# A change to a kernel

A Trainium2 kernel in Tile. Each change is traced through the code before it is run; then its result is given, and at the end why.

## The inputs

The reference program's inputs, by name, type and shape:

~~~text
r_user_embedding: float32 [1024, 128]
r_item_historical_embedding: float32 [1024, 100, 128]
r_item_embedding: float32 [1024, 128]
r_mask: int32 [1024, 100]
r_sequential_length: int32 [1024]
L0_rec_gru_Wih: float32 [384, 128]
L0_rec_gru_Whh: float32 [384, 128]
L0_rec_gru_bih: float32 [384]
L0_rec_gru_bhh: float32 [384]
L0_rec_att_W0: float32 [80, 512]
L0_rec_att_b0: float32 [80]
L0_rec_att_W1: float32 [40, 80]
L0_rec_att_b1: float32 [40]
L0_rec_att_W2: float32 [1, 40]
L0_rec_att_b2: float32 [1]
L0_rec_aug_Wr: float32 [128, 256]
L0_rec_aug_br: float32 [128]
L0_rec_aug_Wu: float32 [128, 256]
L0_rec_aug_bu: float32 [128]
L0_rec_aug_Wh: float32 [128, 256]
L0_rec_aug_bh: float32 [128]
L0_rec_ph_W0: float32 [200, 640]
L0_rec_ph_b0: float32 [200]
L0_rec_ph_W1: float32 [80, 200]
L0_rec_ph_b1: float32 [80]
L0_rec_ph_W2: float32 [1, 80]
L0_rec_ph_b2: float32 [1]
~~~

## The kernel

This version passes the check below.

~~~python
from contextlib import ExitStack
import concourse.bass as bass
import concourse.tile as tile
from concourse import mybir
from concourse.bass import ts
from concourse.masks import make_identity
from concourse._compat import with_exitstack
F32 = mybir.dt.float32
BF16 = mybir.dt.bfloat16
I32 = mybir.dt.int32
AF = mybir.ActivationFunctionType
ALU = mybir.AluOpType
AX = mybir.AxisListType
PSUM = bass.MemoryType.PSUM
DRAM = bass.MemoryType.DRAM
P = 128
B = 1024
T = 100
HB = 512
NH = B // HB
NG = B // P
GH = HB // P
A0, A1 = 80, 40
M0, M1 = 200, 80
MC = 100
RB = (0, 64)
RX = (slice(0, 41), slice(64, 105))
F1 = (slice(0, 40), slice(64, 104))
SC = (40, 104)
F0 = (((slice(41, 121), slice(0, 80)),), ((slice(0, 64), slice(0, 64)), (slice(105, 121), slice(64, 80))))
RK = 121
ENDS = ((*range(8, 89, 8), 92, 96, 98, T), (*range(4, 93, 8), 96, 98, T))
G = 4
NQ = T // G
AHEAD = 2
FULL = [HB] * NQ
TOP, FALL = 556, 21
RAGGED = [min(HB, TOP - FALL * q) for q in range(NQ)]
@with_exitstack
def kernel_body(ctx: ExitStack, tc: tile.TileContext, a: dict, out: bass.AP):
    nc = tc.nc
    const = ctx.enter_context(tc.tile_pool(name="const", bufs=1))
    dram = ctx.enter_context(tc.tile_pool(name="dram", bufs=1, space=DRAM))
    keys_d = [dram.tile([B, G * P], F32, name=f"keys_d{q}") for q in range(NQ)]
    mask_d = dram.tile([T, B], BF16, name="mask_d")
    inv_d = dram.tile([B, 1], I32, name="inv_d")
    over_d = dram.tile([1, 1], I32, name="over_d")
    att_d = [dram.tile([T, HB], F32, name=f"att_d{i}") for i in range(NH)]
    rlen_d = dram.tile([NG, P], F32, name="rlen_d")
    part_d = dram.tile([B, M0], F32, name="part_d")
    def load(name, shape, src=None, dt=F32):
        t = const.tile(shape, dt, name=name)
        nc.sync.dma_start(out=t, in_=a[name] if src is None else src)
        return t
    ident = const.tile([P, P], F32, name="ident")
    item = const.tile([P, B], F32, name="item")
    hist = const.tile([P, B], F32, name="hist")
    pooled = const.tile([P, NG, P], F32, name="pooled")
    alive = const.tile([P, NG, T], F32, name="alive")
    idx = const.tile([P, GH, NH], I32, name="idx")
    h3 = [const.tile([P, HB], F32, name=f"h3_{i}") for i in range(NH)]
    mid = ctx.enter_context(tc.tile_pool(name="mid", bufs=2))
    later = {}
    def gather(dst, src, g, i):
        nc.gpsimd.indirect_dma_start(
            out=dst,
            out_offset=None,
            in_=src,
            in_offset=bass.IndirectOffsetOnAxis(ap=idx[:, g, i : i + 1], axis=0),
        )
    rows = {}
    def load_rows(q, i, widths):
        r = mid.tile([P, GH, G * P], F32, tag="once", name="rows") if q == 0 else (
            rows["pool"].tile([P, GH, G * P], F32, name="rows")
        )
        for g in range(-(-widths[q] // P)):
            gather(r[:, g, :], keys_d[q], g, i)
        rows[q, i] = r
    def gru_phase(pools):
        wih = const.tile([P, 3, P], F32, name="wih")
        nc.sync.dma_start(out=wih, in_=a["wih"])
        xp = pools.enter_context(tc.tile_pool(name="xp", bufs=8))
        x_first = xp.tile([P, HB], F32, name="x")
        nc.sync.dma_start(out=x_first, in_=a["hist_x"][0][:, :HB])
        bih = load("bih", [P, 3])
        bhh = load("bhh", [P, 3])
        x_second = xp.tile([P, HB], F32, name="x")
        nc.sync.dma_start(out=x_second, in_=a["hist_x"][0][:, HB:])
        whh = load("whh", [P, 3, P])
        pre = pools.enter_context(tc.tile_pool(name="pre", bufs=1))
        nc.sync.dma_start(out=item, in_=a["item"])
        w0 = load("w0", [P, 4, A0])
        make_identity(nc, ident)
        brz = const.tile([P, 2], F32, name="brz")
        nc.vector.tensor_add(brz, bih[:, 0:2], bhh[:, 0:2])
        wk, wkq, wq, w12, bm = [], [], [], [], []
        bx = const.tile([P, 1], F32, name="bx")
        for i in range(NH):
            for l, n in ((wk, "wk"), (wkq, "wkq"), (wq, "wq")):
                l.append(const.tile([P, P], F32, name=f"{n}{i}"))
                nc.gpsimd.memset(l[i], 0.0)
            w12.append(const.tile([P, A1 + 1], F32, name=f"w12_{i}"))
            nc.gpsimd.memset(w12[i], 0.0)
            bm.append(const.tile([P, 1], F32, name=f"bm{i}"))
            nc.gpsimd.memset(bm[i], 0.0)
            for f, s in F0[i]:
                nc.vector.tensor_add(wk[i][:, f], w0[:, 0, s], w0[:, 2, s])
                nc.vector.tensor_copy(wkq[i][:, f], w0[:, 3, s])
                nc.vector.tensor_sub(wq[i][:, f], w0[:, 1, s], w0[:, 2, s])
                nc.sync.dma_start(out=w12[i][f, :A1], in_=a["w1"][s, :])
                nc.sync.dma_start(out=bm[i][f, :], in_=a["b0"][s, :])
            nc.sync.dma_start(out=w12[i][F1[i], A1:], in_=a["w2"])
            nc.sync.dma_start(out=bx[F1[i], :], in_=a["b1"])
            nc.sync.dma_start(
                out=bx[SC[i] : SC[i] + 1, :], in_=a["b2"].partition_broadcast(1)
            )
        nc.gpsimd.memset(hist, 0.0)
        q0 = pre.tile([P, B], F32, name="q0")
        hp = pools.enter_context(tc.tile_pool(name="hp", bufs=6))
        wp = pools.enter_context(tc.tile_pool(name="wp", bufs=2))
        sp = pools.enter_context(tc.tile_pool(name="sp", bufs=2))
        kp = pools.enter_context(tc.tile_pool(name="kp", bufs=8))
        ps = pools.enter_context(tc.tile_pool(name="ps", bufs=6, space=PSUM))
        pa = pools.enter_context(tc.tile_pool(name="pa", bufs=2, space=PSUM))
        for i in range(NH):
            pq = pa.tile([P, HB], F32, tag="a", name="pq")
            nc.tensor.matmul(
                pq, lhsT=wq[i], rhs=item[:, ts(i, HB)], start=True, stop=True
            )
            nc.scalar.activation(q0[:, ts(i, HB)], pq, AF.Identity, bias=bm[i])
        def load_later():
            mask_ti = mid.tile([T, B], I32, name="mask_ti", tag="once")
            nc.sync.dma_start(out=mask_ti, in_=a["mask_ti"])
            mask_tb = mid.tile([T, B], BF16, name="mask_tb", tag="once")
            nc.vector.tensor_copy(mask_tb, mask_ti)
            nc.sync.dma_start(out=mask_d, in_=mask_tb)
            yield
            mask_i = mid.tile([P, NG, T], I32, name="mask_i", tag="once")
            nc.sync.dma_start(
                out=mask_i, in_=a["mask"].rearrange("(g p) t -> p g t", p=P)
            )
            on = pre.tile([P, NG, T], F32, name="on")
            nc.vector.tensor_scalar(on, mask_i, 1.0, None, ALU.is_equal)
            later["on"] = on
            yield
            len_i = pre.tile([P, NG], I32, name="len_i")
            nc.sync.dma_start(out=len_i, in_=a["len_i"].rearrange("(g p) -> p g", p=P))
            length = pre.tile([P, NG], F32, name="length")
            nc.vector.tensor_copy(length, len_i)
            step_i = pre.tile([P, T], I32, name="step_i")
            nc.gpsimd.iota(step_i, pattern=[[1, T]], base=0, channel_multiplier=0)
            step = pre.tile([P, T], F32, name="step")
            nc.vector.tensor_copy(step, step_i)
            nc.vector.tensor_tensor(
                out=alive,
                in0=length.unsqueeze(2).to_broadcast([P, NG, T]),
                in1=step.unsqueeze(1).to_broadcast([P, NG, T]),
                op=ALU.is_gt,
            )
            rlen = pre.tile([P, NG], F32, name="rlen")
            nc.vector.reciprocal(rlen, length)
            nc.sync.dma_start(out=rlen_d.rearrange("g p -> p g"), in_=rlen)
            yield
            ones = pre.tile([P, 1], F32, name="ones")
            nc.vector.memset(ones, 1.0)
            count = pa.tile([1, T], F32, tag="a", name="count")
            for g in range(NG):
                nc.tensor.matmul(
                    count, lhsT=ones, rhs=alive[:, g, :], start=g == 0, stop=g == NG - 1
                )
            room_i = pre.tile([1, NQ, G], I32, name="room_i")
            nc.gpsimd.iota(
                room_i, pattern=[[-2 * FALL, NQ], [0, G]], base=2 * TOP, channel_multiplier=0
            )
            room = pre.tile([1, T], F32, name="room")
            nc.vector.tensor_copy(room, room_i.rearrange("o q g -> o (q g)"))
            nc.vector.tensor_scalar_min(room, room, float(B))
            nc.vector.tensor_tensor(out=room, in0=count, in1=room, op=ALU.is_gt)
            over = pre.tile([1, 1], F32, name="over")
            nc.vector.tensor_reduce(over, room, AX.X, ALU.max)
            over_i = pre.tile([1, 1], I32, name="over_i")
            nc.vector.tensor_copy(over_i, over)
            nc.sync.dma_start(out=over_d, in_=over_i)
            yield
            len_r = mid.tile([P, B], I32, name="len_r", tag="once")
            nc.sync.dma_start(out=len_r, in_=a["len_i"].partition_broadcast(P))
            order = mid.tile([P, B], F32, name="order", tag="once")
            nc.vector.tensor_copy(order, len_r)
            yield
            row = mid.tile([P, B], F32, name="row", tag="once")
            nc.gpsimd.iota(
                row,
                pattern=[[1, B]],
                base=0,
                channel_multiplier=0,
                allow_small_or_imprecise_dtypes=True,
            )
            nc.vector.scalar_tensor_tensor(
                out=order, in0=order, scalar=float(B), in1=row, op0=ALU.mult, op1=ALU.subtract
            )
            ids = pre.tile([P, NG], I32, name="ids")
            nc.gpsimd.iota(ids, pattern=[[P, NG]], base=0, channel_multiplier=1)
            own = pre.tile([P, NG], F32, name="own")
            nc.vector.tensor_copy(own, ids)
            nc.vector.scalar_tensor_tensor(
                out=own, in0=length, scalar=float(B), in1=own, op0=ALU.mult, op1=ALU.subtract
            )
            yield
            rank = pre.tile([P, NG], F32, name="rank")
            rank_i = pre.tile([P, NG], I32, name="rank_i")
            for g in range(NG):
                above = mid.tile([P, B], F32, name="above", tag="once")
                nc.vector.tensor_scalar(
                    above, order, own[:, g : g + 1], None, ALU.is_gt
                )
                nc.vector.tensor_reduce(rank[:, g : g + 1], above, AX.X, ALU.add)
                yield
            nc.vector.tensor_copy(rank_i, rank)
            for g in range(NG):
                nc.gpsimd.indirect_dma_start(
                    out=inv_d,
                    out_offset=bass.IndirectOffsetOnAxis(ap=rank_i[:, g : g + 1], axis=0),
                    in_=ids[:, g : g + 1],
                    in_offset=None,
                )
                yield
            ranks = pre.tile([P, HB], F32, name="ranks")
            nc.gpsimd.iota(
                ranks,
                pattern=[[NH, HB]],
                base=0,
                channel_multiplier=0,
                allow_small_or_imprecise_dtypes=True,
            )
            later["ranks"] = ranks
            for i in range(NH):
                r = pre.tile([P, NG], F32, name=f"rank{i}")
                nc.vector.tensor_scalar_add(r, rank, float(-i))
                later[f"rank{i}"] = r
            nc.sync.dma_start(
                out=idx, in_=inv_d.rearrange("(g p i) o -> p g (i o)", p=P, i=NH)
            )
            yield
            for n, shape in (
                ("wr", [P, 2, P]),
                ("wu", [P, 2, P]),
                ("wh", [P, 2, P]),
                ("br", [P, 1]),
                ("bu", [P, 1]),
                ("bh", [P, 1]),
                ("user", [P, B]),
                ("m0", [P, 5, M0]),
                ("c0", [MC, M0 // MC]),
                ("m1", [MC, M0 // MC, M1]),
                ("c1", [M1, 1]),
                ("m2", [M1, 1]),
            ):
                later[n] = load(n, shape)
                yield
            later["c2"] = load("c2", [P, 1], a["c2"].rearrange("a b -> (a b)").partition_broadcast(P))
        class Half:
            def __init__(self, i):
                self.i = i
                self.cols = ts(i, HB)
                self.groups = slice(i * GH, (i + 1) * GH)
                self.h = {}
                self.mv = self.old = None
                self.block = 0
                self.s_b = self.top = self.den = None
                self.stages = []
                self.todo = []
                self.x = {0: x_second if i else x_first}
                self.m = {}
                self.kt = {}
            def load(self, t, again=False):
                if t or again:
                    x = xp.tile([P, HB], F32, name="x")
                    nc.sync.dma_start(out=x, in_=a["hist_x"][t][:, self.cols])
                    self.x[t] = x
            def load_mask(self, t):
                m = xp.tile([P, HB], BF16, name="m")
                nc.sync.dma_start(
                    out=m, in_=mask_d[t, self.cols].partition_broadcast(P)
                )
                self.m[t] = m
            def history(self, t):
                acc = hist[:, self.cols]
                x, m = self.x.pop(t), self.m.pop(t)
                d = wp.tile([P, HB], F32, tag="kw", name="xm")
                nc.gpsimd.tensor_mul(d, x, m)
                nc.gpsimd.tensor_add(acc, acc, d)
            def gru(self, t):
                x = self.x[t]
                h = self.h[t - 1] if t else hist[:, self.cols]
                hn = hp.tile([P, HB], F32, tag="h", name="hn")
                self.h[t] = hn
                def gate(g, parts):
                    p = ps.tile([P, HB], F32, tag="g", name=f"ps{g}")
                    for j, (w, v) in enumerate(parts):
                        nc.tensor.matmul(
                            p,
                            lhsT=w[:, g, :],
                            rhs=v,
                            start=(j == 0),
                            stop=(j == len(parts) - 1),
                        )
                    return p
                both = ((wih, x), (whh, h)) if t else ((wih, x),)
                pr = gate(0, both)
                r = wp.tile([P, HB], F32, tag="r", name="r")
                nc.scalar.activation(r, pr, AF.Sigmoid, bias=brz[:, 0:1])
                if t:
                    ph = gate(2, ((whh, h),))
                pi = gate(2, ((wih, x),))
                pz = gate(1, both)
                nc.scalar.activation(pz, pz, AF.Sigmoid, bias=brz[:, 1:2])
                u = wp.tile([P, HB], F32, tag="u", name="u")
                if t:
                    nc.vector.scalar_tensor_tensor(
                        out=u,
                        in0=ph,
                        scalar=bhh[:, 2:3],
                        in1=r,
                        op0=ALU.add,
                        op1=ALU.mult,
                    )
                else:
                    nc.vector.tensor_scalar_mul(u, r, bhh[:, 2:3])
                nc.vector.tensor_add(pi, pi, u)
                nc.scalar.activation(pi, pi, AF.Tanh, bias=bih[:, 2:3])
                d = wp.tile([P, HB], F32, tag="d", name="d")
                nc.vector.tensor_sub(d, h, pi)
                nc.vector.tensor_mul(d, pz, d)
                nc.vector.tensor_add(hn, pi, d)
            def transpose(self, t):
                q, n = divmod(t, G)
                h = self.h.pop(t) if t < T - 1 else self.h[t]
                if n == 0:
                    self.kt[q] = kp.tile([P, GH, G, P], F32, name="kt")
                kt = self.kt[q]
                p = pa.tile([P, GH, P], F32, tag="a", name="pk")
                for g in range(GH):
                    nc.tensor.transpose(p[:, g, :], h[:, ts(g, P)], ident)
                nc.scalar.copy(kt[:, :, n, :], p)
                if n == G - 1:
                    nc.sync.dma_start(
                        out=keys_d[q][self.cols, :].rearrange("(g p) f -> p g f", p=P),
                        in_=kt.rearrange("p g n f -> p g (n f)"),
                    )
            def attend(self, t):
                i = self.i
                mv = wp.tile([P, HB], F32, name="mv", bufs=4)
                self.old, self.mv = self.mv, mv
                if t == T:
                    nc.gpsimd.memset(mv, 0.0)
                if t >= T:
                    return
                h = self.h[t]
                kq = wp.tile([P, HB], F32, name="kq")
                nc.vector.tensor_mul(kq, h, item[:, self.cols])
                p = pa.tile([P, HB], F32, tag="a", name="pm")
                nc.tensor.matmul(p, lhsT=wk[i], rhs=h, start=True, stop=False)
                nc.tensor.matmul(p, lhsT=wkq[i], rhs=kq, start=False, stop=True)
                f = wp.tile([P, HB], F32, name="f")
                nc.vector.tensor_add(f, p, q0[:, self.cols])
                nc.scalar.activation(mv, f, AF.Relu)
            def score(self, t):
                s = t - 2
                if s < 0:
                    return
                ends = ENDS[self.i]
                b0 = ends[self.block - 1] if self.block else 0
                if s == b0:
                    self.s_b = sp.tile([2 * G, HB], F32, name="s_b", bufs=4)
                nc.sync.dma_start(
                    out=self.s_b[s - b0 : s - b0 + 1, :],
                    in_=self.mv[SC[self.i] : SC[self.i] + 1, :],
                )
                if s == ends[self.block] - 1:
                    self.softmax()
            def softmax(self):
                ends, j = ENDS[self.i], self.block
                b0, b1 = (ends[j - 1] if j else 0), ends[j]
                n, last = b1 - b0, b1 == T
                rows = n + (1 if j else 0)
                on = later["on"][:, self.groups, b0:b1]
                s_b, top_old, den_old = self.s_b, self.top, self.den
                e = sp.tile([P, GH, 2 * G + 1], F32, name="e", bufs=6)
                top = sp.tile([P, GH], F32, name="top", bufs=5)
                den = sp.tile([P, GH], F32, name="den", bufs=5)
                self.top, self.den = top, den
                self.block += 1
                def scores():
                    pt = pa.tile([P, GH, 2 * G], F32, tag="a", name="pt")
                    for g in range(GH):
                        nc.tensor.transpose(
                            pt[:, g, :n], s_b[:n, ts(g, P)], ident[:n, :n]
                        )
                    nc.vector.tensor_mul(e[:, :, :n], pt[:, :, :n], on)
                    nc.vector.tensor_reduce(top, e[:, :, :n], AX.X, ALU.max)
                    if j:
                        nc.vector.tensor_max(top, top, top_old)
                        nc.vector.tensor_sub(e[:, :, n], top_old, top)
                    nc.vector.tensor_sub(
                        e[:, :, :n],
                        e[:, :, :n],
                        top.unsqueeze(2).to_broadcast([P, GH, n]),
                    )
                    nc.scalar.activation(e[:, :, :rows], e[:, :, :rows], AF.Exp)
                def sums():
                    nc.vector.tensor_mul(e[:, :, :n], e[:, :, :n], on)
                    nc.vector.tensor_reduce(den, e[:, :, :n], AX.X, ALU.add)
                    if j:
                        old = sp.tile([P, GH], F32, name="old")
                        nc.vector.tensor_mul(old, den_old, e[:, :, n])
                        nc.vector.tensor_add(den, den, old)
                    if last:
                        nc.vector.reciprocal(den, den)
                    if j:
                        self.todo.append((e, n, None))
                    self.todo += [(e, t - b0, t) for t in range(b0, b1)]
                self.stages += [scores, sums]
            def stage(self):
                if self.stages:
                    self.stages.pop(0)()
            def pool(self, count, eng):
                while count and self.todo:
                    e, n, t = self.todo.pop(0)
                    if t is None:
                        eng.tensor_mul(
                            pooled[:, self.groups, :],
                            pooled[:, self.groups, :],
                            e[:, :, n].unsqueeze(2).to_broadcast([P, GH, P]),
                        )
                        continue
                    count -= 1
                    acc = pooled[:, self.groups, :]
                    k = self.kt[t // G][:, :, t % G, :]
                    w = e[:, :, n].unsqueeze(2).to_broadcast([P, GH, P])
                    if t == 0:
                        eng.tensor_mul(acc, k, w)
                    else:
                        d = wp.tile([P, GH, P], F32, name="kw")
                        eng.tensor_mul(d, k, w)
                        eng.tensor_add(acc, acc, d)
                    if t % G == G - 1:
                        del self.kt[t // G]
            def weights(self):
                att = hp.tile([P, GH, P], F32, tag="h", name="att")
                nc.vector.memset(att[:, :, T:], 0.0)
                nc.vector.tensor_mul(
                    att[:, :, :T], pooled[:, self.groups, :T], alive[:, self.groups, :]
                )
                nc.vector.tensor_mul(
                    att[:, :, :T],
                    att[:, :, :T],
                    self.den.unsqueeze(2).to_broadcast([P, GH, T]),
                )
                self.att = att
            def features(self):
                cols = self.cols
                rlen = xp.tile([P, HB], F32, tag="x", name="rlen")
                nc.sync.dma_start(
                    out=rlen,
                    in_=rlen_d.rearrange("g p -> (g p)")[cols].partition_broadcast(P),
                )
                nc.gpsimd.tensor_mul(hist[:, cols], hist[:, cols], rlen)
                cross = xp.tile([P, HB], F32, tag="x", name="cross")
                nc.gpsimd.tensor_mul(cross, item[:, cols], hist[:, cols])
                part = kp.tile([P, GH, M0], F32, tag="kt", name="part")
                for g in range(GH):
                    b = slice(self.i * HB + g * P, self.i * HB + (g + 1) * P)
                    comb = (later["user"][:, b], item[:, b], hist[:, b], cross[:, ts(g, P)])
                    p = ps.tile([P, M0], F32, tag="g", name="pf")
                    for c, v in enumerate(comb):
                        nc.tensor.matmul(
                            p,
                            lhsT=v,
                            rhs=later["m0"][:, c, :],
                            start=(c == 0),
                            stop=(c == len(comb) - 1),
                        )
                    nc.scalar.copy(part[:, g, :], p)
                nc.sync.dma_start(
                    out=part_d[cols, :].rearrange("(g p) f -> p g f", p=P), in_=part
                )
        def sort_weights():
            sums = [ps.tile([P, HB], F32, tag="g", name="pw") for _ in range(NH)]
            for g in range(NG):
                half = halves[g // GH]
                for i, p in enumerate(sums):
                    here = xp.tile([P, HB], F32, tag="x", name="here")
                    nc.gpsimd.tensor_scalar(
                        here,
                        later["ranks"],
                        later[f"rank{i}"][:, g : g + 1],
                        None,
                        ALU.is_equal,
                    )
                    nc.tensor.matmul(
                        p,
                        lhsT=half.att[:, g % GH, :],
                        rhs=here,
                        start=(g == 0),
                        stop=(g == NG - 1),
                    )
            for i, p in enumerate(sums):
                att = hp.tile([P, HB], F32, tag="h", name="att_t")
                nc.vector.tensor_copy(att, p)
                first = ps.tile([P, HB], F32, tag="g", name="first")
                nc.tensor.matmul(
                    first,
                    lhsT=ident[:, 0:1].to_broadcast([P, P]),
                    rhs=att,
                    start=True,
                    stop=True,
                )
                nc.scalar.copy(h3[i], first)
                nc.sync.dma_start(out=att_d[i], in_=att[:T, :])
        halves = [Half(i) for i in range(NH)]
        def attend_more(t):
            if t:
                p = pa.tile([P, HB], F32, tag="a", name="px")
                for half in halves:
                    i = half.i
                    nc.tensor.matmul(
                        p[RX[i], :],
                        lhsT=w12[i][:RK, :],
                        rhs=half.old[:RK, :],
                        start=True,
                        stop=True,
                    )
                for half in halves:
                    r = RX[half.i]
                    nc.scalar.activation(half.mv[r, :], p[r, :], AF.Relu, bias=bx[r, :])
            for half in halves:
                half.score(t)
        rest = None
        late = 6
        for s in range(T):
            if s == 2:
                rest = load_later()
            if rest is not None:
                next(rest, None)
            for half in halves:
                for n in range(AHEAD, 0, -1) if s == 0 else (AHEAD,):
                    if s + n < T:
                        half.load(s + n)
                        if s + n >= late:
                            half.load_mask(s + n)
                half.gru(s)
                if s:
                    half.attend(s - 1)
                    half.transpose(s - 1)
                if s and half.i:
                    attend_more(s - 1)
                half.stage()
                n, odd = divmod(s - 2 * late, 2)
                if 0 <= n < late and not odd:
                    half.load(n, again=True)
                    half.load_mask(n)
                if s >= late:
                    half.history(s)
                else:
                    half.x.pop(s)
                if 0 <= n < late and odd:
                    half.history(n)
                half.pool(2, nc.gpsimd)
        for half in halves:
            half.attend(T - 1)
            half.transpose(T - 1)
        attend_more(T - 1)
        for half in halves:
            while half.stages:
                half.stage()
        halves[0].pool(T, nc.gpsimd)
        halves[1].pool(T, nc.vector)
        for t in (T, T + 1):
            for half in halves:
                half.attend(t)
            attend_more(t)
        for half in halves:
            while half.stages:
                half.stage()
            half.pool(T, nc.vector)
            half.weights()
        for half in halves:
            half.features()
        sort_weights()
        for i in range(NH):
            load_rows(0, i, FULL)
    def augru_phase(pools, widths):
        wp = pools.enter_context(tc.tile_pool(name="wp3", bufs=3))
        sp = pools.enter_context(tc.tile_pool(name="sp3", bufs=2))
        kp = pools.enter_context(tc.tile_pool(name="kp3", bufs=4))
        ps = pools.enter_context(tc.tile_pool(name="ps3", bufs=6, space=PSUM))
        pa = pools.enter_context(tc.tile_pool(name="pa3", bufs=2, space=PSUM))
        wr, wu, wh = later["wr"], later["wu"], later["wh"]
        keys, att = {}, {(0, i): h3[i] for i in range(NH)}
        rows["pool"] = kp
        def load_att(t, i):
            w = widths[t // G]
            at = wp.tile([P, HB], F32, name="at", bufs=6)
            nc.sync.dma_start(
                out=at[:, :w], in_=att_d[i][t, :w].partition_broadcast(P)
            )
            att[t, i] = at
        def load_key(t, i):
            q, n = divmod(t, G)
            w = widths[q]
            r = rows[q, i]
            p = pa.tile([P, HB], F32, tag="a", name="pk3")
            for g in range(-(-w // P)):
                nc.tensor.transpose(p[:, ts(g, P)], r[:, g, ts(n, P)], ident)
            k = wp.tile([P, HB], F32, name="k3", bufs=6)
            nc.scalar.copy(k[:, :w], p[:, :w])
            keys[t, i] = k
        def step(t, i):
            w = widths[t // G]
            k, at, h = keys.pop((t, i))[:, :w], att.pop((t, i))[:, :w], h3[i][:, :w]
            def gate(m, v, name):
                p = ps.tile([P, HB], F32, tag="g", name=name)[:, :w]
                nc.tensor.matmul(p, lhsT=m[:, 1, :], rhs=k, start=True, stop=v is None)
                if v is not None:
                    nc.tensor.matmul(p, lhsT=m[:, 0, :], rhs=v, start=False, stop=True)
                return p
            r = None
            if t:
                pr = gate(wr, h, "pr")
                r = wp.tile([P, HB], F32, name="r3")[:, :w]
                nc.scalar.activation(pr, pr, AF.Sigmoid, bias=later["br"])
                nc.vector.tensor_mul(r, h, pr)
            pu = gate(wu, h if t else None, "pu")
            nc.scalar.activation(pu, pu, AF.Sigmoid, bias=later["bu"])
            u = wp.tile([P, HB], F32, name="u3")[:, :w]
            nc.vector.tensor_mul(u, pu, at)
            ph = gate(wh, r, "ph")
            nc.scalar.activation(ph, ph, AF.Tanh, bias=later["bh"])
            if t:
                nc.vector.tensor_sub(ph, ph, h)
                nc.vector.tensor_mul(ph, u, ph)
                nc.vector.tensor_add(h, h, ph)
            else:
                nc.vector.tensor_mul(h, u, ph)
        def predict(g, i):
            m0, m1 = later["m0"], later["m1"]
            part = sp.tile([P, M0], F32, name="part3")
            gather(part, part_d, g, i)
            f0 = sp.tile([MC, M0 // MC, P], F32, name="f0")
            for j in range(M0 // MC):
                p0 = ps.tile([MC, P], F32, tag="g", name="p0")
                nc.tensor.matmul(
                    p0, lhsT=part[:, ts(j, MC)], rhs=ident, start=True, stop=False
                )
                nc.tensor.matmul(
                    p0,
                    lhsT=m0[:, 4, ts(j, MC)],
                    rhs=h3[i][:, ts(g, P)],
                    start=False,
                    stop=True,
                )
                nc.scalar.activation(
                    f0[:, j, :], p0, AF.Sigmoid, bias=later["c0"][:, j : j + 1]
                )
            p1 = ps.tile([M1, P], F32, tag="g", name="p1")
            for j in range(M0 // MC):
                nc.tensor.matmul(
                    p1,
                    lhsT=m1[:, j, :],
                    rhs=f0[:, j, :],
                    start=(j == 0),
                    stop=(j == M0 // MC - 1),
                )
            f1 = sp.tile([M1, P], F32, name="f1")
            nc.scalar.activation(f1, p1, AF.Sigmoid, bias=later["c1"])
            p2 = ps.tile([P, 1], F32, tag="g", name="p2")
            nc.tensor.matmul(p2, lhsT=f1, rhs=later["m2"], start=True, stop=True)
            y = sp.tile([P, 1], F32, name="y")
            nc.scalar.activation(y, p2, AF.Sigmoid, bias=later["c2"])
            nc.gpsimd.indirect_dma_start(
                out=out.rearrange("(b o) -> b o", o=1),
                out_offset=bass.IndirectOffsetOnAxis(ap=idx[:, g, i : i + 1], axis=0),
                in_=y,
                in_offset=None,
            )
        for i in range(NH):
            load_key(0, i)
        for i in range(NH):
            load_att(1, i)
            load_rows(1, i, widths)
        for t in range(T):
            q, n = divmod(t, G)
            for i in range(NH):
                if n == 0 and 0 < q < NQ - 1:
                    load_rows(q + 1, i, widths)
                if t + 2 < T:
                    load_att(t + 2, i)
                if t + 1 < T:
                    load_key(t + 1, i)
                step(t, i)
            if n == G - 1:
                left = widths[q + 1] if q + 1 < NQ else 0
                for g in range(GH):
                    if left <= g * P < widths[q]:
                        for i in range(NH):
                            predict(g, i)
    with ExitStack() as pools:
        gru_phase(pools)
    over = nc.values_load(over_d, min_val=0, max_val=1)
    with tc.If(over > 0) as more:
        with ExitStack() as pools:
            augru_phase(pools, FULL)
    with more.Else():
        with ExitStack() as pools:
            augru_phase(pools, RAGGED)
def _laid_out(np, r):
    def blocks(w, k):
        return w.reshape(w.shape[0], k, -1).transpose(2, 1, 0)
    def gates(w):
        return w.reshape(3, P, P).transpose(2, 0, 1)
    w = {k[len("L0_rec_") :]: v for k, v in r.items() if k.startswith("L0_rec_")}
    d = {
        "hist_x": r["r_item_historical_embedding"].transpose(1, 2, 0),
        "user": r["r_user_embedding"].T,
        "item": r["r_item_embedding"].T,
        "mask": r["r_mask"],
        "mask_ti": r["r_mask"].T,
        "len_i": r["r_sequential_length"],
        "wih": gates(w["gru_Wih"]),
        "whh": gates(w["gru_Whh"]),
        "bih": w["gru_bih"].reshape(3, P).T,
        "bhh": w["gru_bhh"].reshape(3, P).T,
        "w0": blocks(w["att_W0"], 4),
        "b0": w["att_b0"].reshape(A0, 1),
        "w1": w["att_W1"].T,
        "b1": w["att_b1"].reshape(A1, 1),
        "w2": w["att_W2"].T,
        "b2": w["att_b2"],
        "wr": blocks(w["aug_Wr"], 2),
        "wu": blocks(w["aug_Wu"], 2),
        "wh": blocks(w["aug_Wh"], 2),
        "br": w["aug_br"].reshape(P, 1),
        "bu": w["aug_bu"].reshape(P, 1),
        "bh": w["aug_bh"].reshape(P, 1),
        "m0": blocks(w["ph_W0"], 5),
        "c0": w["ph_b0"].reshape(M0 // MC, MC).T,
        "m1": blocks(w["ph_W1"], M0 // MC),
        "c1": w["ph_b1"].reshape(M1, 1),
        "m2": w["ph_W2"].T,
        "c2": w["ph_b2"].reshape(1, 1),
    }
    return {k: np.ascontiguousarray(v) for k, v in d.items()}
def kernel(**inputs):
    import numpy as _np
    import concourse.bacc as _bacc
    import concourse.tile as _tile
    from concourse import mybir as _mybir
    from concourse.bass_utils import run_bass_kernel_spmd as _run
    nc = _bacc.Bacc("TRN2", target_bir_lowering=False, num_devices=1)
    arrays, args = {}, {}
    laid = _laid_out(_np, {k: _np.asarray(v) for k, v in inputs.items()})
    for name, v in laid.items():
        arrays[f"in_{name}"] = v
        args[name] = nc.dram_tensor(
            f"in_{name}", v.shape, _mybir.dt.from_np(v.dtype), kind="ExternalInput"
        ).ap()
    out = nc.dram_tensor("out_0", (B,), F32, kind="ExternalOutput").ap()
    with _tile.TileContext(nc) as tc:
        kernel_body(tc, args, out)
    r = _run(nc, [arrays], core_ids=[0])
    return r.results[0]["out_0"]
~~~

## The check

Each version is built for the chip and then run in the instruction-level simulator with its race detector on. The run must end, and the outputs must be finite and agree with the reference within bounds. A version can fail by a data race, a semaphore race, a deadlock, NaN or inf, wrong values, a read of memory that it has not written, or a refusal by the build. The simulator fills memory that was never written with NaN and refuses most reads of bytes that still belong to an earlier tile. Tile gives a tile its slot at its first write; tiles of one tag take their slots in the order in which the code first writes them, while other ready work may be reordered; a deadlock over slots is found when the kernel is built.

## Change 1, to the kernel above

~~~diff
--- before.py
+++ after.py
@@ -33,9 +33,10 @@
 G = 4
 NQ = T // G
 AHEAD = 2
-FULL = [HB] * NQ
-TOP, FALL = 556, 21
-RAGGED = [min(HB, TOP - FALL * q) for q in range(NQ)]
+EIGHTH, FALL = 8, 41
+SPARE = (10, 40)
+ROOM = [[EIGHTH * (HB + n) - FALL * t for t in range(T)] for n in SPARE]
+WIDTHS = [[min(HB, 2 * -(-r // (2 * EIGHTH))) for r in room] for room in ROOM] + [[HB] * T]
 @with_exitstack
 def kernel_body(ctx: ExitStack, tc: tile.TileContext, a: dict, out: bass.AP):
     nc = tc.nc
@@ -73,7 +74,7 @@
         r = mid.tile([P, GH, G * P], F32, tag="once", name="rows") if q == 0 else (
             rows["pool"].tile([P, GH, G * P], F32, name="rows")
         )
-        for g in range(-(-widths[q] // P)):
+        for g in range(-(-widths[q * G] // P)):
             gather(r[:, g, :], keys_d[q], g, i)
         rows[q, i] = r
     def gru_phase(pools):
@@ -168,18 +169,29 @@
                 nc.tensor.matmul(
                     count, lhsT=ones, rhs=alive[:, g, :], start=g == 0, stop=g == NG - 1
                 )
-            room_i = pre.tile([1, NQ, G], I32, name="room_i")
-            nc.gpsimd.iota(
-                room_i, pattern=[[-2 * FALL, NQ], [0, G]], base=2 * TOP, channel_multiplier=0
-            )
-            room = pre.tile([1, T], F32, name="room")
-            nc.vector.tensor_copy(room, room_i.rearrange("o q g -> o (q g)"))
-            nc.vector.tensor_scalar_min(room, room, float(B))
-            nc.vector.tensor_tensor(out=room, in0=count, in1=room, op=ALU.is_gt)
-            over = pre.tile([1, 1], F32, name="over")
-            nc.vector.tensor_reduce(over, room, AX.X, ALU.max)
+            over = pre.tile([1, len(SPARE)], F32, name="over")
+            for j, n in enumerate(SPARE):
+                room_i = pre.tile([1, T], I32, name="room_i")
+                nc.gpsimd.iota(
+                    room_i,
+                    pattern=[[-NH * FALL, T]],
+                    base=NH * EIGHTH * (HB + n),
+                    channel_multiplier=0,
+                )
+                room = pre.tile([1, T], F32, name="room")
+                nc.vector.tensor_copy(room, room_i)
+                nc.vector.scalar_tensor_tensor(
+                    out=room,
+                    in0=count,
+                    scalar=float(EIGHTH),
+                    in1=room,
+                    op0=ALU.mult,
+                    op1=ALU.is_gt,
+                )
+                nc.vector.tensor_reduce(over[:, j : j + 1], room, AX.X, ALU.max)
+            nc.vector.tensor_add(over[:, 0:1], over[:, 0:1], over[:, 1:2])
             over_i = pre.tile([1, 1], I32, name="over_i")
-            nc.vector.tensor_copy(over_i, over)
+            nc.vector.tensor_copy(over_i, over[:, 0:1])
             nc.sync.dma_start(out=over_d, in_=over_i)
             yield
             len_r = mid.tile([P, B], I32, name="len_r", tag="once")
@@ -588,7 +600,7 @@
             half.features()
         sort_weights()
         for i in range(NH):
-            load_rows(0, i, FULL)
+            load_rows(0, i, WIDTHS[-1])
     def augru_phase(pools, widths):
         wp = pools.enter_context(tc.tile_pool(name="wp3", bufs=3))
         sp = pools.enter_context(tc.tile_pool(name="sp3", bufs=2))
@@ -599,7 +611,7 @@
         keys, att = {}, {(0, i): h3[i] for i in range(NH)}
         rows["pool"] = kp
         def load_att(t, i):
-            w = widths[t // G]
+            w = widths[t]
             at = wp.tile([P, HB], F32, name="at", bufs=6)
             nc.sync.dma_start(
                 out=at[:, :w], in_=att_d[i][t, :w].partition_broadcast(P)
@@ -607,7 +619,7 @@
             att[t, i] = at
         def load_key(t, i):
             q, n = divmod(t, G)
-            w = widths[q]
+            w = widths[t]
             r = rows[q, i]
             p = pa.tile([P, HB], F32, tag="a", name="pk3")
             for g in range(-(-w // P)):
@@ -616,7 +628,7 @@
             nc.scalar.copy(k[:, :w], p[:, :w])
             keys[t, i] = k
         def step(t, i):
-            w = widths[t // G]
+            w = widths[t]
             k, at, h = keys.pop((t, i))[:, :w], att.pop((t, i))[:, :w], h3[i][:, :w]
             def gate(m, v, name):
                 p = ps.tile([P, HB], F32, tag="g", name=name)[:, :w]
@@ -698,21 +710,24 @@
                 if t + 1 < T:
                     load_key(t + 1, i)
                 step(t, i)
-            if n == G - 1:
-                left = widths[q + 1] if q + 1 < NQ else 0
-                for g in range(GH):
-                    if left <= g * P < widths[q]:
-                        for i in range(NH):
-                            predict(g, i)
+            left = widths[t + 1] if t + 1 < T else 0
+            for g in range(GH):
+                if left <= g * P < widths[t]:
+                    for i in range(NH):
+                        predict(g, i)
     with ExitStack() as pools:
         gru_phase(pools)
-    over = nc.values_load(over_d, min_val=0, max_val=1)
-    with tc.If(over > 0) as more:
+    def augru(widths):
         with ExitStack() as pools:
-            augru_phase(pools, FULL)
-    with more.Else():
-        with ExitStack() as pools:
-            augru_phase(pools, RAGGED)
+            augru_phase(pools, widths)
+    over = nc.values_load(over_d, min_val=0, max_val=len(SPARE))
+    with tc.If(over < 1) as fits:
+        augru(WIDTHS[0])
+    with fits.Else():
+        with tc.If(over < 2) as fits:
+            augru(WIDTHS[1])
+        with fits.Else():
+            augru(WIDTHS[2])
 def _laid_out(np, r):
     def blocks(w, k):
         return w.reshape(w.shape[0], k, -1).transpose(2, 1, 0)
~~~

### Trace

1. Hunks in order.
- Constants: `FULL`, `TOP`, `RAGGED` go. `EIGHTH, FALL = 8, 41`, `SPARE`, `ROOM` and `WIDTHS` arrive: three lists of T = 100 widths, indexed by step instead of by quad.
- `load_rows`: the group count comes from `widths[q * G]`.
- `load_later`: two passes over `room_i`, `room` (pool `pre`, bufs=1), `over` grows to [1, 2], and a flag sum goes to `over_d`. `count` (PSUM tag "a") is now read twice.
- `load_rows(0, i, WIDTHS[-1])`.
- `load_att`, `load_key`, `step`: `widths[t]`.
- The `predict` calls are tested after every step.
- Branching: one If/Else becomes an If with a nested If/Else, and three bodies.

2. Widths by hand. For n = 10, r = 8·522 − 41t = 4176 − 41t.
- t=0: 2·261 = 522, capped to 512. t=2: r=4094, 2·256 = 512. t=3: r=4053, 2·254 = 508.
- t=50: r=2126, 2·133 = 266. t=99: r=117, 2·8 = 16.
- For n = 40, r = 4416 − 41t. t=99: r=357, 2·23 = 46.

All widths are positive, even and non-increasing, and the first is 512. The third list is 512 throughout. The comprehensions use only module globals defined above them (`HB`, `T`, `B`-derived `NH`).

3. Does the device test match these widths? The iota has base 2·8·522 = 8352 and step −82, so room[t] = 2r. The flag is `count * 8 > 2r`. An unset flag gives count/2 ≤ r/8, and w = 2·ceil(r/16) ≥ r/8. Since w is an integer, w ≥ ceil(count/2). Half 0 holds even ranks, `ranks` having pattern `[[NH, HB]]`, so it holds ceil(count/2) live rows, which fit. Where the cap at 512 acts, count ≤ 1024 keeps ceil(count/2) ≤ 512. The dropped `tensor_scalar_min` therefore loses nothing: at t=0, 8192 > 8352 is false, which is right. Values stay below 2^24, so fp32 is exact.

4. Operand order in `scalar_tensor_tensor`: (in0·scalar) op1 in1 is (count·8) > room. The same form appears in the sorting code as `order*B - row`. in0 is PSUM and in1 is SBUF, so only one tensor input comes from PSUM. Output in place on `room` is elementwise with equal access patterns. Both inputs start at partition 0. Legal.

5. Slots of the two-pass loop. The tag `room_i` has one slot. Pass j=1's iota is its first write and needs the j=0 tile released, whose last accessor is the `tensor_copy` into `room`. The j=1 `room` waits for j=0's `tensor_reduce`. Neither release depends on j=1 work, so no cycle forms. `count` keeps its "a" slot through both passes on VectorE; nothing there needs another "a" tile, so it frees. Space: `room_i` is still 400 bytes and `over` goes from 4 to 8 bytes.

6. Is `over` fully written before `tensor_add(over[:, 0:1], ..., over[:, 1:2])`? j=0 writes column 0 and j=1 writes column 1, by `over[:, j : j + 1]`. Room for n=40 exceeds that for n=10 at every t, so flag 1 implies flag 0 and the sum is 0, 1 or 2. Tile orders the same-engine read after write. `over_i` is copied from column 0 only, [1,1] to [1,1]. `max_val=len(SPARE)` = 2 bounds it.

7. Branch mapping. 0 takes `over < 1` with WIDTHS[0] (both tests fit). 1 takes the inner `over < 2` with WIDTHS[1]. 2 takes WIDTHS[2], full. Rebinding of `fits`: the outer `with fits.Else()` evaluates the outer object before the inner `as fits` replaces it, and the inner `with fits.Else()` then uses the inner one. Each Else directly follows its If. Each body opens its own pools and closes them inside its own branch. `rows["pool"] = kp` is reset per body, and `rows[q, i]` for q ≥ 1 is rewritten before use. `rows[0, i]` is written before the branches and read by whichever one runs. `att` and `keys` are rebuilt per call.

8. Gathered rows against rows read. Quad q gathers ceil(widths[4q]/128) groups. `load_key(t)` reads ceil(widths[t]/128) with t ≥ 4q, so never more. Example, list 0: quad 12 starts at t=48, r=2208, width 276, 3 groups. t=51: r=2085, width 2·131 = 262, 3 groups. t=52: r=2044, 2·128 = 256, 2 groups, and quad 13 gathers exactly 2. Quad 0 is gathered in full. A quad with a crossing inside leaves a gathered group unread, which is harmless. Unwritten columns of `rows` are never transposed.

9. `k[:, :w]` is copied from `p[:, :w]`, where transposes covered ceil(w/128)·128 ≥ w columns. `at[:, :w]` is loaded with the same `widths[t]` that `step(t)` reads. In all three functions the index t is the step being prepared (`load_att(t + 2)`, `load_key(t + 1)`), so the producer and consumer widths agree. At t=99 the guards prevent `widths[100]`, and `left` is 0 through `t + 1 < T`.

10. Is `h3` complete? Step 0 writes all 512 columns in every list. Later steps write `[:, :w]`; columns at or beyond w belong to finished rows, whose attention is zero through `alive`, so omitted updates equal no change.

11. Prediction coverage. Group g runs at the one t where widths[t+1] ≤ 128g < widths[t]. In list 0, g=3 needs a width ≤ 384: t=27 has r=3069, width 384, and t=26 has r=3110, 2·195 = 390. So g=3 is predicted after step 26, and step 27 touches only columns 0..383. g=2 falls after step 51 (262 to 256). g=0 falls at t=99. With full width, `left` is 512 until t=99, when all four run. Each group is predicted once in every list.

12. Can mid-quad `predict` block slots? It takes "g" tiles one after another, each consumed by ScalarE, and its sp3 tiles rotate over two buffers. The four kp3 `rows` tiles hold quads q and q+1 for both halves; a new one is first written at n=0 of its predecessor quad, after quad q−1's last `load_key` at t=4q−2. `predict` touches no kp3 tile. No cyclic wait results.

13. Weighing. No printed line gives a fault. The riskiest new access is the per-step narrow read of `rows` and `k3`, closed by `widths[q * G]` being the largest width of its quad. The remaining doubt is the nested conditional, whose builder internals are not printed; the form itself matches the documented one. The forecast is a pass.

Verdict before the run: it passes the check (chance of passing: 90 in 100).

### Result

The version passed the check. It also gave the right result on a Trainium2 chip.

## Why change 1 passed

A near version was refused by the build:

~~~text
ValueError: Not enough space for pool "kp" with 64 kb per partition, max_allocated=0 in MemoryType.SB. There was 63.78125 kb per partition left
  Pool allocated at kernel.py:123
  line 779, in kernel: kernel_body(tc, args, out)
~~~

From that version to this one:

~~~diff
--- before.py
+++ after.py
@@ -170,6 +170,4 @@
                     count, lhsT=ones, rhs=alive[:, g, :], start=g == 0, stop=g == NG - 1
                 )
-            alive_n = pre.tile([1, T], F32, name="alive_n")
-            nc.vector.tensor_scalar_mul(alive_n, count, float(EIGHTH))
             over = pre.tile([1, len(SPARE)], F32, name="over")
             for j, n in enumerate(SPARE):
@@ -183,5 +181,12 @@
                 room = pre.tile([1, T], F32, name="room")
                 nc.vector.tensor_copy(room, room_i)
-                nc.vector.tensor_tensor(out=room, in0=alive_n, in1=room, op=ALU.is_gt)
+                nc.vector.scalar_tensor_tensor(
+                    out=room,
+                    in0=count,
+                    scalar=float(EIGHTH),
+                    in1=room,
+                    op0=ALU.mult,
+                    op1=ALU.is_gt,
+                )
                 nc.vector.tensor_reduce(over[:, j : j + 1], room, AX.X, ALU.max)
             nc.vector.tensor_add(over[:, 0:1], over[:, 0:1], over[:, 1:2])
~~~

The easiest place to break is SBUF space in `pre`, which has bufs=1 and stays open while `kp` is allocated. `kp` asks for 8 buffers of GH·G·P·4 = 8192 bytes, which is 65536 bytes or 64 kb. The near version had 63.78125 kb left, or 65312 bytes, so it was 224 bytes short.

Its extra tile was `alive_n = pre.tile([1, T], F32, name="alive_n")`. The tile has one row, yet it costs its 400 bytes on every partition, 416 after padding to 32. Without it 65728 bytes remain, 192 more than `kp` needs.

This version reads `count` straight from PSUM in `scalar_tensor_tensor`, with `scalar=float(EIGHTH)` and `op0=ALU.mult`, so no scaled copy exists. `room_i` and `room` keep one 400-byte slot each through both passes. `over` grows from 4 to 8 bytes within one padded 32. The instruction has only one PSUM tensor input, which the Trainium skill's PSUM page allows.

The space rule comes from the message, the padding from the tile allocator's description. The values hold too: an unset flag gives 8·count ≤ 2r, so w ≥ ceil(count/2), and a set flag selects a wider list.

The trace in hindsight. The forecast was right, and steps 3, 8 and 11 carry the value argument. The widths given in steps 2, 8 and 11 recount correctly: 508 at t=3, 384 at t=27, 256 at t=52. Step 2 is wrong in one detail: the comprehensions do not use `NH`, but `HB`, `T`, `EIGHTH`, `FALL`, `SPARE` and `ROOM`, all defined before use, so its conclusion stands.

Step 8 is false in "leaves a gathered group unread". Groups follow `widths[q * G]`, so each one is read at t=4q. In quad 6 of the first list, group 3 is read at t=24 to 26 and only dropped at 27.

Step 5 gave the tile sizes correctly but formed no total, so the 192-byte margin of `kp` was missed. Step 13 then ranked another access as riskiest. Step 4 closed the legality of the fused instruction.

The result settles step 13's doubt about the nested conditional for the build. Which of the three branches ran is not shown.

To carry over, when a change adds or resizes a tile in a bufs=1 pool of a nearly full SBUF, count its padded free-dimension bytes on all partitions, even for a one-row tile, against the requests of all the pools opened after it while it stays open. Check whether a fused instruction that reads PSUM directly makes the extra tile unnecessary.
